# A change to a kernel

A Trainium2 kernel in raw Bass. Each change is traced through the code before it is run; then its result is given, and at the end why.

## The inputs

The reference program's inputs, by name, type and shape:

~~~text
x: float32 [6250, 256]
src: int32 [206250]
dst: int32 [206250]
L0_gnn_W: float32 [256, 64]
L0_gnn_Wl: float32 [4, 64]
L0_gnn_Wr: float32 [4, 64]
L0_gnn_b: float32 [64]
L0_mix_t: float32 [4]
L0_mix_w_qkv: float32 [256, 384]
L0_mix_mem_kv: float32 [2, 4, 32, 4]
L0_mix_w_out: float32 [128, 256]
L0_mix_b_out: float32 [256]
L0_mix_g_out: float32 [256]
L0_mix_g_pre: float32 [256]
L0_ffn_router_w: float32 [8, 256]
L0_ffn_w1: float32 [8, 256, 256]
L0_ffn_b1: float32 [8, 256]
L0_ffn_w2: float32 [8, 256, 256]
L0_ffn_b2: float32 [8, 256]
~~~

## The kernel

This version passes the check below. Parts that the changes do not touch are left out, as marked.

~~~python
import concourse.bass as bass
from concourse import mybir
from contextlib import ExitStack
ALU = mybir.AluOpType
ACT = mybir.ActivationFunctionType
AX = mybir.AxisListType
F32 = mybir.dt.float32
I32 = mybir.dt.int32
U32 = mybir.dt.uint32
P = 128
LN_EPS = 1e-5
TINY = 1e-12
ROW_BITS = 7
NODE_BITS = 13
PAD_NODE = (1 << NODE_BITS) - 1
KEY_BASE = 0x20000000
def make_plan(levels):
    plan = []
    for k in range(1, ROW_BITS + 1):
        plan += [("plain", "A", k, j) for j in range(k - 1, -1, -1)]
    for k in range(ROW_BITS + 1, levels + 1):
        plan.append(("enter", "B", k, k - 1))
        plan += [("plain", "B", k, j) for j in range(k - 2, ROW_BITS - 1, -1)]
        plan.append(("enter", "A", k, ROW_BITS - 1))
        plan += [("plain", "A", k, j) for j in range(ROW_BITS - 2, -1, -1)]
    return plan
def inner(x, w, part):
    v = x[:, part[0]:part[1], :].rearrange("p t (g b l) -> p (t g) b l", b=2, l=w)
    return v[:, :, 0, :], v[:, :, 1, :]
def directed(x, w, a, d, part):
    v = x[:, part[0]:part[1], :].rearrange("p t (g d a b l) -> p (t g) d a b l", d=2, a=a, b=2, l=w)
    return v[:, :, d, :, 0, :], v[:, :, d, :, 1, :]
def outer(x, u, nb):
    n = nb // (2 * u) * (2 * u)
    pairs = []
    if n:
        v = x[:, 0:n, :].rearrange("p (q b u) m -> p q b (u m)", b=2, u=u)
        pairs.append((v[:, :, 0, :], v[:, :, 1, :]))
    left = nb - n - u
    if left > 0:
        pairs.append((x[:, n:n + left, :], x[:, n + u:nb, :]))
        return pairs, (n + left, n + u)
    return pairs, (n, nb)
# ... lines 44 to 58 left out
        def pick(x, d):
            v = x[:, 0:12, :].rearrange("p (q d b) m -> p q d b m", d=2, b=2)
            return v[:, :, d, 0, :], v[:, :, d, 1, :]
# ... lines 62 to 68 left out
def run(eng, n, unroll, head, body):
    end = head + (n - head) // unroll * unroll
    for i in range(head):
        body(i, i % unroll)
    if end > head:
        with eng.Fori(0, (end - head) // unroll) as turn:
            for u in range(unroll):
                body(turn * unroll + (head + u), (head + u) % unroll)
    for i in range(end, n):
        body(i, i % unroll)
def after(eng, sem, i, lag, per=1):
    if isinstance(i, int) and i < lag:
        return
    eng.wait_ge(sem, (i - lag + 1) * per)
def bcast(ap, axis, n):
    v = ap.unsqueeze(axis)
    shape = list(v.shape)
    shape[axis] = n
    return v.broadcast_to(shape)
def gps_layer(nc, x, src, dst, W, Wl, Wr, gnn_b, w_qkv, mem_kv, w_out, b_out, g_out, g_pre,
              router_w, w1, b1, w2, b2, out):
    N, D = x.shape
    E = src.shape[0]
    HD, C = Wl.shape
    _, MH, MD, MEM = mem_kv.shape
    HID = MH * MD
    NE, _, F = w1.shape
    T = -(-N // P)
    TAIL = N - (T - 1) * P
    SCALE = float(MD) ** -0.5
    KC = D // P
    TS = 7
    NS = T // TS
    HALFT = TS * P // 2
    assert T == TS * NS and HID == P and D == HD * C and F == D
    BLK = P * P
    NB = -(-E // BLK)
    LEVELS = (NB * BLK - 1).bit_length()
    assert NB == 13 and LEVELS == 18 and N <= PAD_NODE
    FULL = (NB - 1) * BLK
    ROWS = (E - FULL) // P
    REST = E - FULL - ROWS * P
    HALVES = ((0, 8), (8, NB))
    GT = 2
    GE = GT * P
    RING = 8
    HOTS = 8
    NG = (E + T * (GE - 1)) // GE
    GW = C + HD
    RW = D + HD
    GC = -(-NG // P)
    assert RING % HOTS == 0 and NB * BLK - E >= GE
    plan = make_plan(LEVELS)
    enters = [(n, s) for n, s in enumerate(plan) if s[0] == "enter"]
    table_d = nc.dram_tensor("gather_table", (T * P, GW), F32).ap()
    sorted_d = nc.dram_tensor("sorted_edges", (NB * BLK * 2,), F32).ap()
    groups_d = nc.dram_tensor("group_table", (2, P * GC), I32).ap()
    bases_d = nc.dram_tensor("group_bases", (P * GC,), F32).ap()
    with ExitStack() as ctx:
        def sb(name, shape, dt=F32):
            return ctx.enter_context(nc.sbuf_tensor(name, shape, dt))
        def sem(name):
            return ctx.enter_context(nc.semaphore(name))
        ps = ctx.enter_context(nc.psum_tensor("ps", [P, 8, 512], F32))
        ident = sb("ident", [P, P])
        ones = sb("ones", [P, P])
        lane = sb("lane", [P, P])
        lane_i = sb("lane_i", [P, P], I32)
# ... lines 137 to 140 left out
        base = sb("base", [P, T, D])
        mv = sb("mv", [P, T, 2])
        rstd = sb("rstd", [P, T])
        nmr = sb("nmr", [P, T])
        rsc = sb("rsc", [P, T])
        tmpT = sb("tmpT", [P, T])
        el_all = sb("el_all", [P, T, HD + 1])
        big = sb("big", [P, T * RW])
        kv = big[:, 0:T * 2 * HID].rearrange("p (t c) -> p t c", t=T)
        att = big[:, 0:T * D].rearrange("p (t c) -> p t c", t=T)
        acc = big[:, :].rearrange("p (t c) -> p t c", t=T)
        n_sort = NB * P
        A_Q, A_TB = 0, T * HID
        A_E = A_TB + T * GW
        A_K = A_E + 2 * n_sort
        A_END1 = A_K + 3 * n_sort
        A_W1, A_W2 = 0, NE * KC * F
        A_Y = A_W2 + NE * KC * D
        A_H = A_Y + 2 * KC * TS * P
        A_X = A_H + 2 * KC * TS * P
        A_END2 = A_X + 2 * TS * D
        A_G = A_Y
        arena = sb("arena", [P, max(A_END1, A_END2)])
        q_all = arena[:, A_Q:A_TB].rearrange("p (t c) -> p t c", t=T)
        tb = arena[:, A_TB:A_E].rearrange("p (t c) -> p t c", t=T)
        src_i = arena[:, A_E:A_E + n_sort].bitcast(I32).rearrange("p (t l) -> p t l", t=NB)
        dst_i = arena[:, A_E + n_sort:A_K].bitcast(I32).rearrange("p (t l) -> p t l", t=NB)
        pair = arena[:, A_E:A_K].rearrange("p (t l c) -> p t l c", t=NB, c=2)
        keys = [arena[:, A_K + i * n_sort:A_K + (i + 1) * n_sort].rearrange("p (t l) -> p t l", t=NB) for i in range(2)]
        right = arena[:, A_K + 2 * n_sort:A_END1].rearrange("p (t l) -> p t l", t=NB)
        w1_s = arena[:, A_W1:A_W2].rearrange("p (e k f) -> p e k f", e=NE, k=KC)
        w2_s = arena[:, A_W2:A_Y].rearrange("p (e k f) -> p e k f", e=NE, k=KC)
        yT = [arena[:, A_Y + i * KC * TS * P:A_Y + (i + 1) * KC * TS * P].rearrange("p (k n) -> p k n", k=KC) for i in range(2)]
        hT = [arena[:, A_H + i * KC * TS * P:A_H + (i + 1) * KC * TS * P].rearrange("p (k n) -> p k n", k=KC) for i in range(2)]
        low = arena[:, A_X:A_X + TS * D].rearrange("p (t c) -> p t c", t=TS)
        mid = arena[:, A_X + TS * D:A_END2].rearrange("p (t c) -> p t c", t=TS)
        spare = arena[:, A_END1:A_END2]
        stats = spare[:, 0:T * 6].rearrange("p (t s) -> p t s", t=T)
        wT = spare[0:C, T * 6:T * 6 + KC * P].rearrange("p (k n) -> p k n", k=KC)
        b1_r = spare[0:NE * KC, T * 6 + KC * P:T * 6 + (KC + 1) * P]
        gpre_r = spare[0:KC, T * 6 + (KC + 1) * P:T * 6 + (KC + 2) * P]
        junk = spare[:, 0:NB * P // 2].bitcast(mybir.dt.bfloat16).rearrange("p (t l) -> p t l", t=NB)
        bases = spare[:, 0:P * GC]
        assert P * GC <= A_END2 - A_END1 and A_G + GT * (RING * GW + (HOTS + 2) * P + 2 * RW) <= A_END1
        wcat = sb("wcat", [P, KC, GW + HD + 3 * HID])
        CQ = GW + HD
# ... lines 187 to 218 left out
        DLAG, PLAG = 5, 1
        trow = sb("trow", [3, P * GC + RING], I32)
        kd = [sb(f"kd{i}", [P, GT, 2]) for i in range(RING)]
        def ring(start, n, width):
            return [arena[:, start + i * GT * width:start + (i + 1) * GT * width].rearrange("p (c w) -> p c w", c=GT) for i in range(n)]
        gat = ring(A_G, RING, GW)
        hot = ring(A_G + RING * GT * GW, HOTS, P)
        hotT = ring(A_G + RING * GT * GW + HOTS * GT * P, 2, P)
        wx = ring(A_G + RING * GT * GW + (HOTS + 2) * GT * P, 2, RW)
        loc = [sb(f"loc{i}", [P, GT]) for i in range(2)]
        zed = [sb(f"zed{i}", [P, 3, GT * HD]) for i in range(2)]
# ... lines 230 to 239 left out
        combT = arena[0:NE, A_X:A_X + TS * P].rearrange("p (t n) -> p t n", t=TS)
        turned = ps[:, 0:4, :].rearrange("p a (b m) -> p (a b) m", m=P)[:, 0:NB, :]
        s_const = sem("s_const")
        s_pad = sem("s_pad")
        s_w = sem("s_w")
        s_xl = sem("s_xl")
        s_edges = sem("s_edges")
        s_step = sem("s_step")
        s_once = sem("s_once")
        s_aonce = sem("s_aonce")
# ... lines 250 to 254 left out
        s_base = sem("s_base")
        s_tab = sem("s_tab")
        s_ksub = sem("s_ksub")
        s_kexp = sem("s_kexp")
        s_qTp = sem("s_qTp")
        s_qT = sem("s_qT")
        s_mixp = sem("s_mixp")
        s_soft = sem("s_soft")
        s_scaled = sem("s_scaled")
        s_arow = sem("s_arow")
        s_key = sem("s_key")
# ... lines 266 to 269 left out
        s_row = sem("s_row")
        s_srt = sem("s_srt")
        s_zero = sem("s_zero")
        s_first = sem("s_first")
        s_kd = [sem(f"s_kd{i}") for i in range(RING)]
# ... lines 275 to 277 left out
        s_hTp = sem("s_hTp")
        s_hT = sem("s_hT")
# ... lines 280 to 290 left out
        s_carry = sem("s_carry")
        s_carry_pool = sem("s_carry_pool")
        s_carry_sp = sem("s_carry_sp")
        s_h = sem("s_h")
        s_g = sem("s_g")
        s_y = sem("s_y")
        s_moe = sem("s_moe")
        s_out = [sem("s_out0"), sem("s_out1")]
        block = ctx.enter_context(nc.Block())
        at = {}
        def sl(i, n=1):
            return slice(i, i + n) if isinstance(i, int) else bass.ds(i, n)
        NW = 16
        FIRST = 1
        assert RING * GE <= FIRST * BLK
        EARLY = 30
        LATE = [(EARLY, 39), (39, T)]
        COUNTS = [0, 0, 13, 8, 12, 16]
        assert sum(COUNTS) == T
        CTX = [(0, 21), (21, T)]
        ROWS_AT = 6
        CHUNKS = [(12 * c, 12 * c + 12) for c in range(3)] + [(36, T)]
        assert (LEVELS - ROW_BITS) == ROWS_AT + len(CHUNKS) + 1
        PD = ["den", "rden", "avg", "bias", "neg", "elu", "x2", "stats", "mv", "rstd", "nmr", "lmax", "lsub", "lsum",
              "lrec", "prob", "top", "topi", "topf", "psum", "pmax", "prec", "w", "eq1", "c1", "eq2", "c2", "comb"] + [f"b2{u}" for u in range(4)]
        PA = ["eexp", "sd", "y"] + [f"yT{t}" for t in range(TS)] + ["lexp", "cTa", "cTb"]
        PP = [f"yTp{t}" for t in range(TS)] + ["logits", "cTpa", "cTpb"] + [f"b2p{u}" for u in range(4)]
        def count(names, st, name):
            return st * len(names) + names.index(name) + 1
        UNITS = [(0, 2), (2, 4), (4, 6), (6, 7)]
        NU = len(UNITS)
        def gathered(g, u):
            return (g - u) * (16 * GT // RING) + 16 * GT
        def loaded(g, u):
            return (g - u) * (16 // RING) + 16
        def blocks_of(eng, row, g):
            return nc.values_load_multi_w_load_instructions(
                trow[row:row + 1, sl(g, RING)], engines=[eng.engine], min_val=0, max_val=T - 1,
                skip_runtime_bounds_check_because="DVE clamps the block to T - 1 where it works the table out, and the rest of the row is zero")[1]
        @block.vector
        def _(dve):
            n = [0]
            def step(ins, name=None):
                ins.then_inc(s_step, 1)
                n[0] += 1
                if name:
                    at[name] = n[0]
                dve.wait_ge(s_step, n[0])
            dve.wait_ge(s_const, 4)
            step(dve.memset(eps_t[:, :], LN_EPS))
# ... lines 341 to 450 left out
            for kind, side, k, j in plan:
                a, b = keys[cur], keys[1 - cur]
                if (k, j) == (ROW_BITS, ROW_BITS - 1):
# ... lines 454 to 457 left out
                    a, b = b, a
                if kind == "plain" and j >= 2 * ROW_BITS:
                    dve.wait_ge(s_key, m)
                    reads, lone = outer(a, 1 << (j - 2 * ROW_BITS), NB)
                    for (al, ah), (bl, bh) in zip(reads, outer(b, 1 << (j - 2 * ROW_BITS), NB)[0]):
                        dve.tensor_tensor(bl, al, ah, ALU.min).then_inc(s_key, 1)
                        dve.tensor_tensor(bh, al, ah, ALU.max).then_inc(s_key, 1)
# ... lines 465 to 468 left out
                elif kind == "plain":
                    w = 1 << (j if side == "A" else j - ROW_BITS)
                    for h, part in enumerate(HALVES):
                        dve.wait_ge(s_key, done[h])
                        if side == "A" and k < ROW_BITS:
                            views = [(directed(a, w, 1 << (k - 1 - j), d, part), directed(b, w, 1 << (k - 1 - j), d, part), d) for d in range(2)]
                        else:
# ... lines 476 to 481 left out
                else:
                    parts = ((0, NB),) if side == "B" and k > 2 * ROW_BITS else HALVES
                    for h, part in enumerate(parts):
                        entries += 1
                        dve.wait_ge(s_right, entries)
                        pairs, lone = enter_pairs(k, part, NB) if side == "B" else ([(lambda v: inner(v, P // 2, part), 0)], None)
                        for pick, sign in pairs:
                            left, rite, (bl, bh) = pick(turned)[0], pick(right)[1], pick(b)
# ... lines 490 to 499 left out
                        done[h] = m
                    if len(parts) == 1:
                        done = [m, m]
                cur = 1 - cur
                if side == "A" and k > ROW_BITS:
                    attention(k - ROW_BITS - 1, ROW_BITS - 1 - j)
                at[(kind, side, k, j)] = (list(done), cur)
            dve.wait_ge(s_key, m)
            dve.wait_ge(s_cnt, T)
            for name, r in (("pair0", slice(0, FIRST)), ("pair", slice(FIRST, NB))):
                res, tmp = keys[cur][:, r, :], keys[1 - cur][:, r, :]
                step(dve.tensor_scalar(tmp.bitcast(I32), res.bitcast(I32), NODE_BITS, PAD_NODE, ALU.logical_shift_right, ALU.bitwise_and))
                step(dve.tensor_scalar(pair[:, r, :, 1].bitcast(I32), res.bitcast(I32), PAD_NODE, None, ALU.bitwise_and))
                step(dve.tensor_copy(pair[:, r, :, 0], tmp.bitcast(I32)), name)
            dve.wait_ge(s_row, 64)
            home = [None]
            def logit(g, u, part):
# ... lines 517 to 521 left out
                    dve.wait_ge(s_gat[u], gathered(g, u))
                    dve.tensor_tensor(zz[0], pz[:, :, 0:HD], gat[u][:, :, C:GW], ALU.add).then_inc(s_z, 1)
                if part == 1:
                    dve.wait_ge(s_z, g * 3 + 1)
                    dve.scalar_tensor_tensor(out=zz[1], in0=zz[0], scalar=0.2, in1=zz[0], op0=ALU.mult, op1=ALU.max).then_inc(s_z, 1)
                if part == 2:
                    dve.wait_ge(s_z, g * 3 + 2)
                    dve.tensor_tensor(zz[2], pz[:, :, HD:HD + 1].broadcast_to([P, GT, HD]), zz[1], ALU.min).then_inc(s_z, 1)
            def one_hot(g, u):
                dve.wait_ge(s_loc, g + 1)
                after(dve, s_agg, g, HOTS)
                dve.tensor_tensor(hot[u % HOTS][:, :, :], bcast(lane[:, :], 1, GT), bcast(loc[u % 2][:, :], 2, P), ALU.is_equal).then_inc(s_hot, 1)
            def weigh(g, u):
                par = u % 2
                dve.wait_ge(s_e, g + 1)
                e4 = bcast(wx[par][:, :, D:RW], 3, C)
                x4 = bcast(gat[u][:, :, 0:C], 2, HD)
                dve.tensor_tensor(wx[par][:, :, 0:D].rearrange("p c (h d) -> p c h d", h=HD), x4, e4, ALU.mult).then_inc(s_wx, 1)
            def add_up(g, par, b):
                dve.wait_ge(s_agg, g + 1)
                if isinstance(g, int) and g == 0:
                    dve.wait_ge(s_zero, 1)
                after(dve, s_acc, g, 1)
                dve.tensor_tensor(acc[:, bass.ds(b, 1), :], ps[:, 4 + par:5 + par, 0:RW], acc[:, bass.ds(b, 1), :], ALU.add).then_inc(s_acc, 1)
            def group(g, u):
                now = g if isinstance(g, int) else NG // 2
                thinks = 2 <= now < NG + 2
                if u == 0:
                    home[0] = blocks_of(dve, 1, g)
                if thinks:
                    logit(g - 2, (u - 2) % RING, 0)
                if now < NG:
                    one_hot(g, u)
                if thinks:
                    logit(g - 2, (u - 2) % RING, 1)
                if 5 <= now < NG + 5:
                    add_up(g - 5, (u - 5) % 2, home[0][u])
                if thinks:
                    logit(g - 2, (u - 2) % RING, 2)
                if 3 <= now < NG + 3:
                    weigh(g - 3, (u - 3) % RING)
            run(dve, NG, RING, RING, group)
            for g in range(NG, NG + 5):
                group(g, g % RING)
            dve.wait_ge(s_acc, NG)
            def did(ins, st, name, plain=False):
                ins.then_inc(s_pd, 1)
                dve.wait_ge(s_pd, count(PD, st, name))
                if plain:
                    dve.sem_inc(s_carry, 1)
            def prepare(st, par, e):
                accs = acc[:, sl(st * TS, TS), :]
                rows = base[:, sl(st * TS, TS), :]
                m4 = mid.rearrange("p t (h d) -> p t h d", h=HD)
                dn = [den[:, k_, :].rearrange("p (t h) -> p t h", t=TS) for k_ in range(2)]
                r = [rt[:, k_, :].rearrange("p (t e) -> p t e", t=TS) for k_ in range(6)]
                lg = ps[:, 6, 0:TS * NE].rearrange("p (t e) -> p t e", t=TS)
                if e == 0:
                    did(dve.tensor_scalar(dn[0], accs[:, :, D:RW], TINY, None, ALU.max), st, "den")
                    did(dve.reciprocal(dn[1], dn[0]), st, "rden")
                    after(dve, s_yin, st, 1)
# ... lines 583 to 590 left out
                if e == 2:
                    for t in range(TS):
                        ins = dve.bn_stats(st2[:, t, :], base[:, sl(st * TS + t), :])
                    did(ins, st, "stats", True)
                    for t in range(TS):
# ... lines 596 to 604 left out
                if e == 6:
# ... lines 606 to 619 left out
                    did(dve.tensor_tensor(top[:, :, 2:4], top[:, :, 0:2], bcast(rs[:, 0, :], 2, 2), ALU.mult), st, "w")
                    for c, (q0, q1) in enumerate((("eq1", "c1"), ("eq2", "c2"))):
                        did(dve.tensor_tensor(r[3 + c], bcast(lane[:, 0:NE], 1, TS), topf[:, :, c:c + 1].broadcast_to([P, TS, NE]), ALU.is_equal), st, q0)
                        did(dve.tensor_tensor(r[3 + c], r[3 + c], top[:, :, 2 + c:3 + c].broadcast_to([P, TS, NE]), ALU.mult), st, q1)
                    did(dve.tensor_tensor(comb[par][:, :, :], r[3], r[4], ALU.add), st, "comb")
                if e == 7:
                    dve.wait_ge(s_yin, st + 1)
                    for u, (t0, t1) in enumerate(UNITS):
                        dve.wait_ge(s_pp, count(PP, st, f"b2p{u}"))
                        tok = base[:, sl(st * TS + t0, t1 - t0), :]
                        did(dve.tensor_tensor(tok, ps[:, 6 + u % 2, 0:(t1 - t0) * D].rearrange("p (t c) -> p t c", c=D),
                                              tok, ALU.add), st, f"b2{u}")
            def gather_in(st, par, e, u):
                unit = (st * NE + e) * NU + u
                dve.wait_ge(s_y, unit + 1)
                if not (isinstance(unit, int) and unit < NU):
                    dve.wait_ge(s_moe, unit - NU + 1)
                t0, t1 = UNITS[u]
                for t in range(t0, t1):
                    tok = base[:, sl(st * TS + t), :]
                    ins = dve.scalar_tensor_tensor(out=tok, in0=ps[:, 4 + u % 2:5 + u % 2, (t - t0) * D:(t - t0 + 1) * D],
                                                   scalar=comb[par][:, t, e:e + 1], in1=tok, op0=ALU.mult, op1=ALU.add)
                ins.then_inc(s_moe, 1)
            def supertile(st, par, last=False):
                for e in range(NE):
                    if not last:
                        prepare(st + 1, 1 - par, e)
                    for u in range(NU):
                        gather_in(st, par, e, u)
# ... lines 649 to 653 left out
        def _(pe):
# ... lines 655 to 667 left out
            pe.transpose(small[:, o:o + KC], gpre_r[:, :], ident[0:KC, 0:KC]).then_inc(s_once, 1)
            pe.wait_ge(s_step, at["small"])
            for k in range(KC):
                ins = pe.matmul(ps[:, 5, k * 2 * HD:(k + 1) * 2 * HD], wT[:, k, :], wlrT[:, :], start=True, stop=True)
            ins.then_inc(s_once, 1)
            pe.wait_ge(s_step, at["wcat"])
            def turn_x(i, u):
                pe.wait_ge(s_xn, i + 1)
                after(pe, s_xT, i, 2)
                for k in range(KC):
                    ins = pe.transpose(ps[:, 4 + u, k * P:k * P + P], xn[u][:, k * P:k * P + P], ident[:, :])
                ins.then_inc(s_xTp, 1)
            def project(i, u):
                pe.wait_ge(s_xT, i + 1)
                after(pe, s_kv, i, 2)
                for k in range(KC):
                    ins = pe.matmul(ps[:, 6 + u, 0:CQ + 3 * HID], xnT[u][:, k, :], wcat[:, k, :], start=(k == 0), stop=(k == KC - 1))
                ins.then_inc(s_proj, 1)
            def tile(i, u):
                turn_x(i, u)
                if not (isinstance(i, int) and i == 0):
                    project(i - 1, 1 - u)
            run(pe, EARLY, 2, 4, tile)
            def turn_q(t):
                if t >= 2:
                    pe.wait_ge(s_qT, t - 1)
                pe.transpose(ps[:, 6 + t % 2, 0:P], q_all[:, t, :], ident[:, :]).then_inc(s_qTp, 1)
            def mix(t):
                pe.wait_ge(s_qT, t + 1)
                if t >= 2:
                    pe.wait_ge(s_arow, t - 1)
                pe.matmul(ps[:, 4 + t % 2, 0:D], qT[t % 2], mixw[:, :], start=True, stop=False)
                pe.matmul(ps[:, 4 + t % 2, 0:D], ones[0:1, :], rows_b[0:1, 0, :], start=False, stop=True).then_inc(s_mixp, 1)
            def attention(piece):
                if piece < len(LATE):
# ... lines 703 to 706 left out
                if piece == 2:
                    pe.wait_ge(s_step, at["kmaxp"])
                    pe.transpose(ps[:, 4, 0:P], kmaxp[:, :], ident[:, :]).then_inc(s_once, 1)
                    pe.wait_ge(s_step, at["kdiag"])
                    pe.matmul(ps[:, 5, 0:P], ones[:, :], kdiag[:, :], start=True, stop=True).then_inc(s_once, 1)
                    pe.wait_ge(s_aonce, 3)
                    pe.transpose(ps[0:MEM, 6, 0:P], mexp[:, :], ident[:, :])
# ... lines 714 to 721 left out
                if piece == 4:
                    pe.wait_ge(s_step, at["memT"])
                    pe.matmul(ps[:, 7, 0:HID], memT[:, 1, :], memT[:, 0, :], start=False, stop=True)
                    pe.matmul(ps[:, 4, 0:1], memT[:, 0, :], ones[0:MEM, 0:1], start=False, stop=True).then_inc(s_once, 1)
                if piece == 5:
                    pe.wait_ge(s_step, at["ctxm"])
                    pe.matmul(ps[:, 5, 0:D], ctxm[:, :], wout_s[:, :], start=True, stop=True).then_inc(s_once, 1)
                if 0 <= piece - ROWS_AT < len(CHUNKS):
                    t0, t1 = CHUNKS[piece - ROWS_AT]
                    if t0 == 0:
                        pe.wait_ge(s_step, at["mixw"])
                        pe.wait_ge(s_cnt, T)
                        pe.matmul(ps[:, 5, 0:T], ones[:, :], cnt[:, :], start=True, stop=True).then_inc(s_once, 1)
                        pe.wait_ge(s_step, at["starts"])
                        pe.wait_ge(s_soft, 2)
                    for t in range(t0, t1):
# ... lines 738 to 751 left out
            def turn_hot(g, u):
                par = u % 2
                pe.wait_ge(s_hot, g + 1)
                after(pe, s_hT, g, 2)
                for c in range(GT):
                    ins = pe.transpose(ps[:, par, c * P:c * P + P], hot[u % HOTS][:, c, :], ident[:, :])
                ins.then_inc(s_hTp, 1)
            def aggregate(g, u):
                par = u % 2
                pe.wait_ge(s_wx, g + 1)
                after(pe, s_acc, g, 2)
                for c in range(GT):
                    ins = pe.matmul(ps[:, 4 + par, 0:RW], hot[u % HOTS][:, c, :], wx[par][:, c, :], start=(c == 0), stop=(c == GT - 1))
                ins.then_inc(s_agg, 1)
            home = [None]
            def spread_el(g, u, b):
                par = u % 2
                pe.wait_ge(s_hT, g + 1)
                after(pe, s_z, g, 2, 3)
                for c in range(GT):
                    ins = pe.matmul(ps[:, 2 + par, c * (HD + 1):(c + 1) * (HD + 1)], hotT[par][:, c, :],
                                    el_all[:, bass.ds(b, 1), :].rearrange("p a h -> p (a h)"), start=True, stop=True)
                ins.then_inc(s_el, 1)
            def group(g, u):
                now = g if isinstance(g, int) else NG // 2
                if u == 0:
                    home[0] = blocks_of(pe, 2, g)
                if 4 <= now < NG + 4:
                    aggregate(g - 4, (u - 4) % RING)
                if 1 <= now < NG + 1:
                    spread_el(g - 1, (u - 1) % RING, home[0][u])
                if now < NG:
                    turn_hot(g, u)
# ... lines 785 to 819 left out
            def hidden(st, par, e):
                for f in range(KC):
                    for c in range(2):
                        bank = (st * NE + e) * 4 + f * 2 + c
                        after(pe, s_g, bank, 4)
                        for k in range(KC):
                            ins = pe.matmul(ps[:, f * 2 + c, 0:HALFT], w1_s[:, e, k, f * P:f * P + P],
                                            yT[par][:, k, c * HALFT:(c + 1) * HALFT], start=(k == 0), stop=(k == KC - 1))
                        ins.then_inc(s_h, 1)
            def outward(st, par, e):
                pe.wait_ge(s_g, (st * NE + e) * 4 + 4)
                for u, (t0, t1) in enumerate(UNITS):
                    unit = (st * NE + e) * NU + u
                    after(pe, s_moe, unit, 2)
                    for t in range(t0, t1):
                        for k in range(KC):
                            ins = pe.matmul(ps[:, 4 + u % 2, (t - t0) * D:(t - t0 + 1) * D], hT[e % 2][:, k, t * P:t * P + P],
                                            w2_s[:, e, k, :], start=(k == 0), stop=(k == KC - 1))
                    ins.then_inc(s_y, 1)
            def supertile(st, par, last=False):
                for e in range(NE):
                    if not last:
                        prepare(st + 1, 1 - par, e)
                    if e < NE - 1:
                        hidden(st, par, e + 1)
                    elif not last:
                        hidden(st + 1, 1 - par, 0)
                    outward(st, par, e)
# ... lines 848 to 856 left out
        def _(act):
            act.wait_ge(s_step, at["mv"])
            act.activation(tmpT[:, :], mv[:, :, 1], ACT.Sqrt, bias=eps_t[:, 0:1]).then_inc(s_aonce, 1)
            act.wait_ge(s_step, at["norm2"])
            act.activation(tmpT[:, :], tmpT[:, :], ACT.Sqrt, scale=float(D)).then_inc(s_aonce, 1)
            act.wait_ge(s_step, at["rsc"])
            def normalise(i, u):
                after(act, s_xTp, i, 2)
                after(act, s_base, i, 2)
                act.activation(xn[u][:, :], base[:, i, :] if isinstance(i, int) else base[:, sl(i), :].rearrange("p a c -> p (a c)"),
                               ACT.Identity, bias=nmr[:, sl(i)], scale=rstd[:, sl(i)]).then_inc(s_xn, 1)
            def copy_xT(i, u):
                act.wait_ge(s_xTp, i + 1)
                after(act, s_proj, i, 2)
                act.activation(xnT[u][:, :, :], ps[:, 4 + u, 0:D].rearrange("p (k n) -> p k n", k=KC), ACT.Copy).then_inc(s_xT, 1)
            def store(i, u):
                act.wait_ge(s_proj, i + 1)
                proj = ps[:, 6 + u:7 + u, :]
                act.activation(tb[:, sl(i), :], proj[:, :, 0:GW], ACT.Copy)
                act.activation(el_all[:, sl(i), 0:HD], proj[:, :, GW:CQ], ACT.Copy)
                act.activation(q_all[:, sl(i), :], proj[:, :, CQ:CQ + HID], ACT.Copy, scale=rsc[:, sl(i)])
                act.activation(kv[:, sl(i), :], proj[:, :, CQ + HID:CQ + 3 * HID], ACT.Copy, scale=rsc[:, sl(i)]).then_inc(s_kv, 1)
            def tile(i, u):
                now = i if isinstance(i, int) else T // 2
                if now < T:
                    normalise(i, u)
                if 1 <= now < T + 1:
                    copy_xT(i - 1, 1 - u)
                if 2 <= now:
                    store(i - 2, u)
            run(act, EARLY, 2, 2, tile)
            def count_sources(blocks):
                for b in blocks:
                    if b:
                        act.wait_ge(s_cnt, b)
                    act.activation(junk, src_i, ACT.Sign, bias=nthr[:, b:b + 1], accum_out=cnt[:, b:b + 1]).then_inc(s_cnt, 1)
            def copy_qT(t):
                act.wait_ge(s_qTp, t + 1)
                if t >= 2:
                    act.wait_ge(s_mixp, t - 1)
                act.activation(qT[t % 2], ps[:, 6 + t % 2, 0:P], ACT.Copy).then_inc(s_qT, 1)
            def row(t):
                act.wait_ge(s_mixp, t + 1)
                act.activation(att[:, t, :], ps[:, 4 + t % 2, 0:D], ACT.Copy)
                if t:
                    act.wait_ge(s_arow, t)
                act.activation(sq[:, :], ps[:, 4 + t % 2, 0:D], ACT.Square, accum_out=ss[:, t:t + 1]).then_inc(s_arow, 1)
            def attention(piece):
                if piece < len(LATE):
                    t0, t1 = LATE[piece]
                    for t in range(t0, t1 + 2 * (t1 == T)):
                        tile(t, t % 2)
                if piece == 2:
                    act.wait_ge(s_step, at["nkmx"])
                    act.activation(mexp[:, :], mk_t[:, 0, :], ACT.Exp, bias=kmx[:, 2:3]).then_inc(s_aonce, 1)
                if piece == 3:
# ... lines 913 to 916 left out
                if piece == 4:
                    act.wait_ge(s_soft, 1)
                    act.activation(q_all[:, :, :], q_all[:, :, :], ACT.Exp).then_inc(s_aonce, 1)
                if 0 <= piece - ROWS_AT < len(CHUNKS):
                    t0, t1 = CHUNKS[piece - ROWS_AT]
                    for t in range(t0, t1):
                        copy_qT(t)
                        if t > t0:
                            row(t - 1)
                    row(t1 - 1)
                    act.wait_ge(s_arow, t1)
                    act.activation(ss[:, t0:t1], ss[:, t0:t1], ACT.Sqrt, scale=1.0 / D).then_inc(s_aonce, 1)
            act.wait_ge(s_edges, 96)
            turns = 0
            counted = 0
            for i, (_, side, k, j) in enters:
                parts = ((0, NB),) if side == "B" and k > 2 * ROW_BITS else HALVES
                for part in parts:
                    turns += 2 // len(parts)
                    act.wait_ge(s_turned, turns)
                    pairs = enter_pairs(k, part, NB)[0] if side == "B" else [(lambda v: inner(v, P // 2, part), 0)]
                    for pick, _ in pairs:
                        ins = act.activation(pick(right)[1], pick(turned)[1], ACT.Copy)
                    ins.then_inc(s_right, 1)
                if side == "A":
                    level = k - ROW_BITS - 1
                    attention(level)
                    if level < len(COUNTS):
                        count_sources(range(counted, counted + COUNTS[level]))
                        counted += COUNTS[level]
            act.wait_ge(s_scaled, 3 * len(CHUNKS))
            act.activation(big[:, :], ones[:, 0:1].broadcast_to([P, T * RW]), ACT.Copy, scale=0.0).then_inc(s_zero, 1)
            act.wait_ge(s_srt, 16)
            act.wait_ge(s_tab, 16)
            act.wait_ge(s_step, at["pair"])
            for e in range(NE):
                act.dma_start(w1_s[:, e, :, :], w1[e].rearrange("(k p) f -> p k f", p=P)).then_inc(s_ew, 16)
                act.dma_start(w2_s[:, e, :, :], w2[e].rearrange("(k p) f -> p k f", p=P)).then_inc(s_ew, 16)
            def weights(g, u):
                par = u % 2
                act.wait_ge(s_z, g * 3 + 3)
                after(act, s_agg, g, 2)
                act.activation(wx[par][:, :, D:RW], zed[par][:, 2, :].rearrange("p (c h) -> p c h", c=GT), ACT.Exp).then_inc(s_e, 1)
            def copy_hot(g, u):
                par = u % 2
                act.wait_ge(s_hTp, g + 1)
                after(act, s_el, g, 2)
                act.activation(hotT[par][:, :, :], ps[:, par, 0:GT * P].rearrange("p (c n) -> p c n", c=GT), ACT.Copy).then_inc(s_hT, 1)
            def locate(g, u):
                act.wait_ge(s_kd[u], loaded(g, u))
                after(act, s_hot, g, 2)
                act.activation(loc[u % 2][:, :], kd[u][:, :, 0], ACT.Identity, bias=bases[:, sl(g)]).then_inc(s_loc, 1)
            def group(g, u):
                now = g if isinstance(g, int) else NG // 2
                if now < NG:
                    locate(g, u)
                if 1 <= now < NG + 1:
                    copy_hot(g - 1, (u - 1) % RING)
                if 3 <= now < NG + 3:
                    weights(g - 3, (u - 3) % RING)
            act.wait_ge(s_row, 64)
            run(act, NG, RING, RING, group)
            for g in range(NG, NG + 3):
                group(g, g % RING)
            def did(ins):
                ins.then_inc(s_pa, 1)
            def prepare(st, par, e):
                if e == 1:
                    act.wait_ge(s_pd, count(PD, st, "neg"))
                    did(act.activation(low, low, ACT.Exp))
                if e == 2:
                    act.wait_ge(s_pd, count(PD, st, "mv"))
                    did(act.activation(ln2[:, 0, :], mv2[:, :, 1], ACT.Sqrt, bias=eps_t[:, 0:1]))
                if e == 3:
                    act.wait_ge(s_pd, count(PD, st, "nmr"))
                    for t in range(TS):
                        ins = act.activation(mid[:, t:t + 1, :], base[:, sl(st * TS + t), :], ACT.Identity, bias=ln2[:, 2, t:t + 1], scale=ln2[:, 1, t:t + 1])
                    did(ins)
                if e == 4:
                    for t in range(TS):
                        act.wait_ge(s_pp, count(PP, st, f"yTp{t}"))
                        did(act.activation(yT[par][:, :, t * P:t * P + P], ps[:, 6 + t % 2, 0:D].rearrange("p (k n) -> p k n", k=KC), ACT.Copy))
                if e == 5:
                    act.wait_ge(s_pd, count(PD, st, "lsub"))
                    did(act.activation(rt[:, 1, :], rt[:, 0, :], ACT.Exp))
                if e == 7:
                    act.wait_ge(s_pp, count(PP, st, "cTpa"))
                    did(act.activation(combT[:, 0:4, :], ps[0:NE, 7, :].rearrange("p (t n) -> p t n", t=4), ACT.Copy))
                    act.wait_ge(s_pp, count(PP, st, "cTpb"))
                    did(act.activation(combT[:, 4:TS, :], ps[0:NE, 6, 0:(TS - 4) * P].rearrange("p (t n) -> p t n", t=TS - 4), ACT.Copy))
            def gelus(st, par, e):
                last_unit = (st * NE + e - 1) * NU
                if not (isinstance(last_unit, int) and last_unit <= 0):
                    act.wait_ge(s_y, last_unit)
                for f in range(KC):
                    for c in range(2):
                        act.wait_ge(s_h, (st * NE + e) * 4 + f * 2 + c + 1)
                        act.activation(hT[e % 2][:, f, c * HALFT:(c + 1) * HALFT], ps[:, f * 2 + c, 0:HALFT], ACT.Gelu,
                                       bias=b1_t[:, e, f:f + 1]).then_inc(s_g, 1)
            def supertile(st, par, last=False):
                for e in range(NE):
                    if not last:
                        prepare(st + 1, 1 - par, e)
                    if e < NE - 1:
                        gelus(st, par, e + 1)
                    elif not last:
                        gelus(st + 1, 1 - par, 0)
# ... lines 1024 to 1031 left out
        def _(pool):
            pool.memset(src_i[:, NB - 1, :], PAD_NODE).then_inc(s_pad, 1)
            pool.memset(dst_i[:, NB - 1, :], 0).then_inc(s_pad, 1)
            pool.memset(trow[:, :], 0).then_inc(s_pad, 1)
            pool.memset(base[:, T - 1, :], 0.0).then_inc(s_pad, 1)
            pool.memset(ident[:, :], 0.0).then_inc(s_pad, 1)
            pool.memset(ones[:, :], 1.0).then_inc(s_const, 1)
            pool.iota(lane_i[:, :], [[1, P]], base=0, channel_multiplier=0).then_inc(s_const, 1)
            pool.iota(row_i[:, :], [[1, 1]], base=0, channel_multiplier=GC).then_inc(s_const, 1)
# ... lines 1041 to 1043 left out
            def add_x(i, u):
                pool.wait_ge(s_xn, i + 1)
                b = base[:, sl(i), :]
                pool.tensor_tensor(b, b, xn[u][:, :].unsqueeze(1), ALU.add).then_inc(s_base, 1)
            run(pool, T, 2, 2, add_x)
            pool.wait_ge(s_step, at["kmaxb"])
            for c in range(NS):
                kc = kv[:, TS * c:TS * c + TS, 0:HID]
                pool.tensor_tensor(kc, kc, bcast(kmaxb[:, :], 1, TS), ALU.subtract).then_inc(s_ksub, 1)
            q4 = q_all[:, :, :].rearrange("p t (h d) -> p (t h) d", h=MH)
            pool.wait_ge(s_step, at["qmax"])
            pool.tensor_tensor(q4, q4, bcast(qst[:, 0, :], 2, MD), ALU.subtract).then_inc(s_soft, 1)
            pool.wait_ge(s_step, at["qrec"])
            pool.tensor_tensor(q4, q4, bcast(qst[:, 1, :], 2, MD), ALU.mult).then_inc(s_soft, 1)
            for c, (t0, t1) in enumerate(CHUNKS):
                pool.wait_ge(s_step, at[f"scale{c}"])
                rows, n_ = att[:, t0:t1, :], t1 - t0
                pool.tensor_tensor(rows, rows, bcast(tmpT[:, t0:t1], 2, D), ALU.mult).then_inc(s_scaled, 1)
                pool.wait_ge(s_scaled, 3 * c + 1)
                pool.tensor_tensor(rows, rows, bcast(rows_b[:, 1, :], 1, n_), ALU.mult).then_inc(s_scaled, 1)
                pool.wait_ge(s_scaled, 3 * c + 2)
                pool.tensor_tensor(base[:, t0:t1, :], base[:, t0:t1, :], rows, ALU.add).then_inc(s_scaled, 1)
            pool.wait_ge(s_tab, 16)
            def gather(g, u):
                pool.wait_ge(s_kd[u], loaded(g, u))
                after(pool, s_wx, g, RING)
                pool.sem_inc(s_carry_pool, 1)
                for c in range(GT):
                    pool.indirect_dma_start(gat[u][:, c, :], None, table_d,
                                            bass.IndirectOffsetOnAxis(ap=kd[u][:, c, 1:2].bitcast(I32), axis=0)).then_inc(s_gat[u], 16)
            run(pool, NG, RING, RING, gather)
            def seed(st, par):
                pool.wait_ge(s_pa, count(PA, st, "y"))
                tok = base[:, sl(st * TS, TS), :]
                pool.tensor_tensor(tok, tok, mid, ALU.add).then_inc(s_yin, 1)
            run(pool, NS, 2, 2, seed)
        @block.sync
        def _(sp):
            loads = [(wcat[:, k, 0:C], W[k * P:k * P + P, :]) for k in range(KC)]
            loads += [(wcat[:, k, CQ:], w_qkv[k * P:k * P + P, :]) for k in range(KC)]
            loads += [(wlr[0:HD, :], Wr), (wlr[HD:2 * HD, :], Wl), (rw_s[:, :], router_w), (wout_s[:, :], w_out), (b2_s[:, :], b2)]
            loads += [(b1_r[:, :], b1.rearrange("e (k p) -> (e k) p", p=P)), (gpre_r[:, :], g_pre.rearrange("(k p) -> k p", p=P))]
            loads += [(mk_t[:, a, :], mem_kv[a].rearrange("h d m -> (h d) m")) for a in range(2)]
            for dst_, src_ in loads:
                sp.dma_start(dst_, src_).then_inc(s_w, 16)
# ... lines 1089 to 1092 left out
            xm = x[0:(T - 1) * P, :].rearrange("(t p) c -> p t c", p=P)
            for c in range(4):
                sp.dma_start(base[:, 12 * c:12 * c + 12, :], xm[:, 12 * c:12 * c + 12, :]).then_inc(s_xl, 16)
            sp.dma_start(base[0:TAIL, T - 1, :], x[(T - 1) * P:N, :]).then_inc(s_xl, 16)
            for buf, d in ((src_i, src), (dst_i, dst)):
                sp.dma_start(buf[:, 0:NB - 1, :], d[0:FULL].rearrange("(t m l) -> m t l", m=P, l=P)).then_inc(s_edges, 16)
                sp.dma_start(buf[0:ROWS, NB - 1, :], d[FULL:FULL + ROWS * P].rearrange("(m l) -> m l", l=P)).then_inc(s_edges, 16)
                sp.dma_start(buf[ROWS:ROWS + 1, NB - 1, 0:REST], d[FULL + ROWS * P:E].rearrange("(m l) -> m l", m=1)).then_inc(s_edges, 16)
            sp.wait_ge(s_kv, T)
            sp.dma_start(table_d.rearrange("(t p) c -> p t c", p=P), tb).then_inc(s_tab, 16)
            sp.wait_ge(s_step, at["groups"])
            sp.dma_start(groups_d.rearrange("a (p c) -> p a c", c=GC), gout[:, :, :]).then_inc(s_gtd, 16)
            sp.dma_start(bases_d.rearrange("(p c) -> p c", c=GC), gsum[:, 3, :]).then_inc(s_gtd, 16)
            sp.wait_ge(s_gtd, 32)
            sp.dma_start(trow[0:1, 0:P * GC], groups_d[0:1, :]).then_inc(s_row, 16)
            sp.dma_start(trow[1:2, DLAG:DLAG + P * GC], groups_d[1:2, :]).then_inc(s_row, 16)
            sp.dma_start(trow[2:3, PLAG:PLAG + P * GC], groups_d[1:2, :]).then_inc(s_row, 16)
            sp.dma_start(bases[:, :], bases_d.partition_broadcast(P)).then_inc(s_row, 16)
            in_d, in_s = sorted_d.rearrange("(t m c) -> m t c", m=P, c=2 * P), pair.rearrange("p t l c -> p t (l c)")
            sp.wait_ge(s_step, at["pair0"])
            sp.dma_start(in_d[:, 0:FIRST, :], in_s[:, 0:FIRST, :]).then_inc(s_first, 16)
            sp.wait_ge(s_step, at["pair"])
            sp.dma_start(in_d[:, FIRST:NB, :], in_s[:, FIRST:NB, :]).then_inc(s_srt, 16)
            sp.wait_ge(s_first, 16)
            sp.wait_ge(s_row, 64)
            def load_group(g, u):
                first = sp.value_load(trow[0:1, sl(g)], min_val=0, max_val=E * 2)
                if isinstance(g, int) and g == RING - 1:
                    sp.wait_ge(s_srt, 16)
                if not (isinstance(g, int) and g < RING):
                    sp.wait_ge(s_loc, g - RING + 1)
                    sp.wait_ge(s_gat[u], gathered(g, u) - 16 * GT)
                    sp.sem_inc(s_carry_sp, 1)
                sp.dma_start(kd[u][:, :, :].rearrange("p c a -> p (c a)"),
                             sorted_d[bass.ds(first, GE * 2)].rearrange("(p c) -> p c", p=P)).then_inc(s_kd[u], 16)
            run(sp, NG, RING, RING, load_group)
            def store(st, par):
                sp.wait_ge(s_moe, (st + 1) * (NE * NU))
                rows = out[0:(T - 1) * P, :].rearrange("(t p) c -> p t c", p=P)
                if isinstance(st, int) and st == NS - 1:
                    sp.dma_start(rows[:, TS * st:T - 1, :], base[:, TS * st:T - 1, :]).then_inc(s_out[par], 16)
                    sp.dma_start(out[(T - 1) * P:N, :], base[0:TAIL, T - 1, :]).then_inc(s_out[par], 16)
                else:
                    sp.dma_start(rows[:, sl(st * TS, TS), :], base[:, sl(st * TS, TS), :]).then_inc(s_out[par], 16)
            run(sp, NS - 1, 2, 2, store)
            store(NS - 1, (NS - 1) % 2)
            sp.wait_ge(s_out[0], 16 * ((NS + 1) // 2 + 1))
            sp.wait_ge(s_out[1], 16 * (NS // 2))
_INS = ["x", "src", "dst", "L0_gnn_W", "L0_gnn_Wl", "L0_gnn_Wr", "L0_gnn_b", "L0_mix_w_qkv", "L0_mix_mem_kv", "L0_mix_w_out",
        "L0_mix_b_out", "L0_mix_g_out", "L0_mix_g_pre", "L0_ffn_router_w", "L0_ffn_w1", "L0_ffn_b1", "L0_ffn_w2", "L0_ffn_b2"]
_OUTS = [((6250, 256), "float32")]
def kernel(**inputs):
    import numpy as _np
    import concourse.bacc as _bacc
    from concourse import mybir as _mybir
# ... lines 1148 to 1150 left out
    for name in _INS:
        a = _np.ascontiguousarray(inputs[name])
        arrays[f"in_{name}_dram"] = a
        args.append(nc.dram_tensor(f"in_{name}_dram", a.shape, _mybir.dt.from_np(a.dtype), kind="ExternalInput").ap())
    for i, (shape, dtype) in enumerate(_OUTS):
        dt = _mybir.dt.from_np(_np.dtype(dtype))
        args.append(nc.dram_tensor(f"out_{i}_dram", shape, dt, kind="ExternalOutput").ap())
# ... lines 1158 to 1161 left out
~~~

## The check

Each version is built for the chip and then run in the instruction-level simulator with its race detector on. The run must end, and the outputs must be finite and agree with the reference within bounds. A version can fail by a data race, a semaphore race, a deadlock, NaN or inf, wrong values, a read of memory that it has not written, or a refusal by the build. The simulator fills memory that was never written with NaN and refuses most reads of bytes that still belong to an earlier tile.

## Change 1, to the kernel above

~~~diff
--- before.py
+++ after.py
@@ -309,7 +309,7 @@
         assert sum(COUNTS) == T
         CTX = [(0, 21), (21, T)]
         ROWS_AT = 6
-        CHUNKS = [(12 * c, 12 * c + 12) for c in range(3)] + [(36, T)]
+        CHUNKS = [(0, 11), (11, 24), (24, 38), (38, T)]
         assert (LEVELS - ROW_BITS) == ROWS_AT + len(CHUNKS) + 1
         PD = ["den", "rden", "avg", "bias", "neg", "elu", "x2", "stats", "mv", "rstd", "nmr", "lmax", "lsub", "lsum",
               "lrec", "prob", "top", "topi", "topf", "psum", "pmax", "prec", "w", "eq1", "c1", "eq2", "c2", "comb"] + [f"b2{u}" for u in range(4)]
@@ -540,7 +540,7 @@
             def add_up(g, par, b):
                 dve.wait_ge(s_agg, g + 1)
                 if isinstance(g, int) and g == 0:
-                    dve.wait_ge(s_zero, 1)
+                    dve.wait_ge(s_zero, 2)
                 after(dve, s_acc, g, 1)
                 dve.tensor_tensor(acc[:, bass.ds(b, 1), :], ps[:, 4 + par:5 + par, 0:RW], acc[:, bass.ds(b, 1), :], ALU.add).then_inc(s_acc, 1)
             def group(g, u):
@@ -944,12 +944,14 @@
                     if level < len(COUNTS):
                         count_sources(range(counted, counted + COUNTS[level]))
                         counted += COUNTS[level]
-            act.wait_ge(s_scaled, 3 * len(CHUNKS))
-            act.activation(big[:, :], ones[:, 0:1].broadcast_to([P, T * RW]), ACT.Copy, scale=0.0).then_inc(s_zero, 1)
-            act.wait_ge(s_srt, 16)
-            act.wait_ge(s_tab, 16)
-            act.wait_ge(s_step, at["pair"])
-            for e in range(NE):
+            kept = CHUNKS[-1][0] * D
+            for n_, (c0, c1) in enumerate(((0, kept), (kept, T * RW))):
+                act.wait_ge(s_scaled, 3 * (len(CHUNKS) - 1 + n_))
+                act.activation(big[:, c0:c1], ones[:, 0:1].broadcast_to([P, c1 - c0]), ACT.Copy, scale=0.0).then_inc(s_zero, 1)
+            def load_expert(e):
+                if e == 0:
+                    act.wait_ge(s_tab, 16)
+                    act.wait_ge(s_qTp, T)
                 act.dma_start(w1_s[:, e, :, :], w1[e].rearrange("(k p) f -> p k f", p=P)).then_inc(s_ew, 16)
                 act.dma_start(w2_s[:, e, :, :], w2[e].rearrange("(k p) f -> p k f", p=P)).then_inc(s_ew, 16)
             def weights(g, u):
@@ -974,6 +976,9 @@
                     copy_hot(g - 1, (u - 1) % RING)
                 if 3 <= now < NG + 3:
                     weights(g - 3, (u - 3) % RING)
+                if isinstance(g, int) and g < NE:
+                    load_expert(g)
+            assert NE <= RING
             act.wait_ge(s_row, 64)
             run(act, NG, RING, RING, group)
             for g in range(NG, NG + 3):
@@ -1111,18 +1116,19 @@
             in_d, in_s = sorted_d.rearrange("(t m c) -> m t c", m=P, c=2 * P), pair.rearrange("p t l c -> p t (l c)")
             sp.wait_ge(s_step, at["pair0"])
             sp.dma_start(in_d[:, 0:FIRST, :], in_s[:, 0:FIRST, :]).then_inc(s_first, 16)
-            sp.wait_ge(s_step, at["pair"])
-            sp.dma_start(in_d[:, FIRST:NB, :], in_s[:, FIRST:NB, :]).then_inc(s_srt, 16)
             sp.wait_ge(s_first, 16)
             sp.wait_ge(s_row, 64)
             def load_group(g, u):
-                first = sp.value_load(trow[0:1, sl(g)], min_val=0, max_val=E * 2)
+                if isinstance(g, int) and g == RING // 2:
+                    sp.wait_ge(s_step, at["pair"])
+                    sp.dma_start(in_d[:, FIRST:NB, :], in_s[:, FIRST:NB, :]).then_inc(s_srt, 16)
                 if isinstance(g, int) and g == RING - 1:
                     sp.wait_ge(s_srt, 16)
                 if not (isinstance(g, int) and g < RING):
                     sp.wait_ge(s_loc, g - RING + 1)
                     sp.wait_ge(s_gat[u], gathered(g, u) - 16 * GT)
                     sp.sem_inc(s_carry_sp, 1)
+                first = sp.value_load(trow[0:1, sl(g)], min_val=0, max_val=E * 2)
                 sp.dma_start(kd[u][:, :, :].rearrange("p c a -> p (c a)"),
                              sorted_d[bass.ds(first, GE * 2)].rearrange("(p c) -> p c", p=P)).then_inc(s_kd[u], 16)
             run(sp, NG, RING, RING, load_group)
~~~

### Trace

1. The diff, hunk by hunk.
- `CHUNKS` becomes (0,11), (11,24), (24,38), (38,T): still four pieces. It sets `att` row ranges, `s_scaled` counts and the transposes that raise `s_qTp`.
- `add_up` at g = 0 waits `s_zero` 2 instead of 1.
- ACT clears `big` in two pieces, each raising `s_zero`. It drops its waits on `s_srt` 16 and on `at["pair"]`, and the weight loads move into `load_expert(e)` with waits on `s_tab` and `s_qTp`.
- ACT's `group` calls `load_expert(g)` for g < NE; an assert NE <= RING is added.
- SP moves the store of pair blocks 1 to 12 (`s_srt`) into `load_group(4)`, and puts `value_load` after the waits.

2. Chunk sums. The pieces hold 11+13+14+11 = 49 = T rows, and the count stays at four, so the assert 11 == 6+4+1 holds. The ACT, PE and Pool loops read `CHUNKS` itself. DVE's `attention` is partly left out, as are the PE lines around the chunk loop, so nothing is claimed for those.

3. Clearing `big`. D is 256 (out has 256 columns), so `kept` = 38*256 = 9728. The first clear waits for `s_scaled` 9. Pool raises it three times per chunk, each time after its previous wait, so 9 means chunks 0 to 2 have been added into `base`. Could Pool still be reading chunk 3? It can, but `att` rows 38 to 48 begin at 9728, outside the first clear. The second clear waits for 12. ACT's own `row` writes of `att` are covered by the Pool steps that consume them. The two `s_zero` increments match `dve.wait_ge(s_zero, 2)`, so DVE's first accumulate follows both clears.

4. Weight loads against the arena. `prepare` has a branch for e == 7 whose `b2{u}` steps are counted, and the new assert gives NE <= RING = 8, so NE = 8. With KC = 2 and F = D = 256, w1 and w2 take 4096 elements each: 0 to 8192, hence `A_Y` = `A_G` = 8192. `q_all` takes 0 to 49*128 = 6272, and `tb` follows.
The last reads of `q_all` printed are the PE transposes, one `s_qTp` each, so `s_qTp` T closes them. `s_tab` 16 closes the table store reading `tb`.
D = HD*C, and a projection of C+2*HD+384 columns must fit one 512-column bank. HD may be 4, 8, 16 or 32. For HD = 4, GW = 68 and `A_E` = 6272+3332 = 9604, so weights do not touch `pair`. HD = 8 and HD = 32 give GW = 40 and `A_E` = 8232, also clear. HD = 16 gives 7840, where they would touch it. On the likely shapes, then, the weights themselves need no `s_srt`.

5. What else did the deleted `act.wait_ge(s_srt, 16)` hold? It stood before `run(act, NG, RING, RING, group)`, so every `locate`, and thus every `s_loc` increment, followed completion of the second pair store. The rings at `A_G` live over the same arena.
For HD = 4, in elements: `gat` 8192 to 9280; `hot[u]` at 9280+256u up to 11328; `hotT` 11328 to 11840; `wx` 11840 to 12880. `pair` runs 9604 to 9604+3328 = 12932, with block t at 9604+256t. The second store reads 9860 to 12932. Thus `hot[2]` is 9792 to 10048 and overlaps blocks 0 and 1; `hotT[0]` is 11328 to 11584 and overlaps blocks 6 and 7.
For HD = 8, `hot[0]` is 8832 to 9088, inside `pair` blocks 2 and 3 (8744 to 9256). The overlap exists for every admissible HD.

6. The first trips by hand, HD = 4. SP waits `s_first` 16 and `s_row` 64, then issues loads 0, 1, 2 and 3 into `kd`. Only at g = 4 does it wait `at["pair"]` and issue the `s_srt` store. Only at g = 7 does it wait for `s_srt`.
ACT `locate(0)` waits `s_kd[0]` 16, which load 0 alone can meet, and raises `s_loc` to 1. DVE `one_hot(0)` waits `s_loc` 1 and writes `hot[0]` (9280 to 9536, outside `pair`). PE `turn_hot(0)` waits `s_hot` 1 and raises `s_hTp`. ACT's `group(1)` runs `copy_hot(0)`: it waits `s_hTp` 1, `after(act, s_el, 0, 2)` returns at once, and it writes `hotT[0]`. No wait on that chain concerns `s_srt`.

7. Does DVE program order close it? DVE finishes the `pair` steps before the groups, so the data has been written. That orders the writes of `pair`, not the DMA's reads of it. SP is released by the same `at["pair"]` value and reads on its own. Does issuing the store early help? The store is issued after load 3, and ACT needs only load 0. Even an issued store gives no order: the Trainium skill's DMA page states that only the full completion increment tells that the transfer has finished.

8. Other possible closers. `load_expert(0)` waits `s_tab` and `s_qTp`, neither tied to the pair store. `one_hot(2)` waits `s_loc` 3, which comes from load 2, ahead of the store in SP's own stream; `after(dve, s_agg, 2, 8)` returns. Between them `logit(0, 0, 0)` waits on `s_gat[0]` and on lines left out, but its gather needs only `s_kd[0]` and `s_tab`. `copy_hot(0)` precedes even that. Load 7's wait reaches `locate(7)` onward only. The suspicion stands: ACT's write of `hotT[0]`, then DVE's of `hot[2]`, are unordered with the SP store's reads of `pair`.

9. Remaining hunk. Moving `value_load` past the waits only delays a read of `trow`, already covered by `s_row` 64. All of g = 4 and g = 7 fall in the head of 8, so the integer tests fire. Load 7 waits on a store issued three trips before, and that store depends only on a DVE step already reached without loads: no cycle.

10. Weighing. The clears, counts and weight regions close on the shapes considered. The deleted `s_srt` wait also guarded the ring buffers over `pair[:, 1:13]`, and nothing printed replaces it. If the write lands first, sorted edges would be corrupted too, but that depends on timing; the missing order is present on every schedule. The forecast is a data race in SBUF between the pair store and the `hotT`/`hot` writes.

Verdict before the run: it fails with a data race (chance of passing: 5 in 100).

### Result

The version failed with a data race.

~~~text
RaceCondition: Single-core race (core 0)
WRITE(arena) without proper synchronization with prior op READ(arena) that updates s_srt to 16, but this WRITE only waited on s_srt >= 0. The prior op is SDMA packets on HWDGE queue of SP (qSPDynamicHW) engines 0,1,2,3,4,5,6,7,8,9,10,11,12,13,14,15 (#39 on engine 0).
Prior Instruction I-9782 :  SP DMACopy wait:S[s_step]>=74 out=[dt.float32@sorted_edges_set+32768:[[256, 128], [32768, 12], [1, 256]]] in=[dt.float32@arena_set+9860:[[18944, 128], [256, 12], [1, 256]]] queue=qSPDynamicHW mode=Copy oob_is_err=True cce_op=AluOpType.bypass single_packet=False ant_dge_precooked=True  update:S[s_srt]+=16
Current Instruction I-8108 : ACT Activation wait:S[s_hTp]>=1 out=[dt.float32@arena_set+11328:[[18944, 128], [1, 256]]] in=[dt.float32@ps_set:[[4096, 128], [1, 256]], 0, 1, 0] func=ActivationFunctionType.Copy  update:S[s_hT]++1
~~~

## Trying a fix

Steps 5, 6 and 8 found this: I-8108 writes `hotT[0]` at 11328 with `s_srt` uncounted, while I-9782 reads `pair` from 9860. The same slip frees `one_hot(0)`: `hot[0]`, 9280 to 9536, lies in `tb`, before `load_expert(0)` waits `s_tab`. Both completion waits must return.

~~~diff
--- before.py
+++ after.py
@@ -963,4 +963,6 @@
                 par = u % 2
                 act.wait_ge(s_hTp, g + 1)
+                if isinstance(g, int) and g == 0:
+                    act.wait_ge(s_srt, 16)
                 after(act, s_el, g, 2)
                 act.activation(hotT[par][:, :, :], ps[:, par, 0:GT * P].rearrange("p (c n) -> p c n", c=GT), ACT.Copy).then_inc(s_hT, 1)
@@ -980,4 +982,5 @@
                     load_expert(g)
             assert NE <= RING
+            act.wait_ge(s_tab, 16)
             act.wait_ge(s_row, 64)
             run(act, NG, RING, RING, group)
~~~

ACT now counts the pair store before `hotT[0]`; `locate(2)` and `weights(0)` follow, so `hot[2]` and `wx` follow too. `hot[1]` meets only block 0, covered by `s_first`. The early `s_tab` wait orders `hot[0]` and `hot[1]` after the table store. SP issues `s_srt` after four loads needing nothing from ACT's groups, so no cycle appears. The risk left is in unseen DVE and PE lines around the uneven chunks and the weight loads. Chance of passing: 86 in 100.

The patched version passed the check.

The run confirms that the two waits together clear the check; it does not show that both are needed. "Both completion waits must return" is false by the printed code, and so is the claim that the slip frees `one_hot(0)`. The table store and the `s_first` store are SP DMAs over 128 partitions, so both use the same 16 rings. On each ring the increment of `s_first` is a later write, so it comes after the table store's reads of `tb`. SP waits `s_first` 16 before load 0, and `locate(0)` waits for load 0, so `hot[0]` and `hot[1]` were already ordered after those reads. Only the `s_srt` wait cures the reported race. The patched version was not run on a chip. "`hot[1]` meets only block 0" is false: 9536 to 9604 is also `tb`. The patch cures the fault. It gives up starting `copy_hot(0)` before the pair store ends; the `s_tab` wait in `load_expert` is now redundant.

## Why change 1 failed

The deciding rule is on the Trainium skill's DMA page: issuing a DMA does not show that it has finished, and its full semaphore increment does. The message shows that the write counted no increment of `s_srt`. Loads 0 and 1, which ACT does wait for, stand before the pair store in SP's stream, so they order nothing after its reads. Before the change, ACT counted both the pair store and the table store ahead of its group loop. Every `locate`, and with it every write of `hot`, `hotT` and `wx` that followed, inherited that order. A chip could store overwritten edges (not run).

The trace in hindsight. The forecast was right. Steps 5 and 6 decided it: the deleted wait also guarded the rings, and the chain from load 0 to `copy_hot(0)` carries no `s_srt`.

One claim is false: step 7 says that ACT needs only load 0, and step 6 passes over `locate(1)`, which stands before `copy_hot(0)` in ACT's `group(1)` and waits for load 1. Load 1 also precedes the store, so the forecast stands.

Step 4 left HD open on "likely shapes". The message's arena offset 9860 is 9604 + 256, which fits HD = 4, and its row of 18944 equals `A_END2`. Step 2 leaves DVE's chunk code unjudged, and step 8 rests partly on the left-out lines of `logit`; neither is needed for the reported pair. The DVE writes of `hot[2]` over block 1 are a further pair, not reported.

The trace checked the moved `s_tab` wait for the weights alone. It did not ask what that wait had held for `hot[0]` and `hot[1]`, which reach into `tb` for HD = 4. No message reported that pair, and SP's wait for `s_first` already orders it.

To carry over. When a wait is deleted or moved because the transfers right after it no longer need it there, check every later write on that engine, and on engines it releases, against the bytes the awaited DMA still reads, and look for another order that already covers them, such as a later DMA on the same rings whose completion is counted.
